# A change to a kernel

A Trainium2 kernel in raw Bass. Each change is traced through the code before it is run; then its result is given, and at the end why.

## The inputs

From the reference program:

~~~python
kernel_name = 'mk_xattn_ffn_d1_seqx_r4_185b08'
~~~

The reference program's inputs, by name, type and shape:

~~~text
x: float32 [8, 512, 256]
ctx_1024: float32 [8, 512, 256]
fside_1xSxS2_0: float32 [1, 512, 512]
mask_BxS2_bk0: bool [8, 512]
L0_xattn_in_proj_w: float32 [768, 256]
L0_xattn_in_proj_b: float32 [768]
L0_xattn_out_proj_w: float32 [256, 256]
L0_xattn_out_proj_b: float32 [256]
L0_ffn_w_gate: float32 [704, 256]
L0_ffn_w_up: float32 [704, 256]
L0_ffn_w_down: float32 [256, 704]
~~~

## The kernel

This version passes the check below. Parts that the changes do not touch are left out, as marked.

~~~python
from contextlib import ExitStack
import concourse.bass as bass
from concourse import mybir
P = 128
F32 = mybir.dt.float32
F32R = mybir.dt.float32r
U32 = mybir.dt.uint32
U8 = mybir.dt.uint8
ALU = mybir.AluOpType
ACT = mybir.ActivationFunctionType
AX = mybir.AxisListType
H, D = 16, 16
# ... lines 13 to 20 left out
def xattn_ffn(nc, x, ctx, bias, mask, w_in, b_in, w_out, b_out, w_gate, w_up, w_down, out):
    B, S, E = x.shape
    I = w_gate.shape[0]
    NT = S // P
    EC = E // P
# ... lines 26 to 37 left out
    RING = 13
# ... lines 39 to 44 left out
    with cx:
        def sb(name, shape, dt=F32):
            return cx.enter_context(nc.sbuf_tensor(name, shape, dt))
        def sem(name):
            return cx.enter_context(nc.semaphore(name))
        ident = sb("ident", [P, P])
# ... lines 51 to 70 left out
        prob = cut(RING, S)
# ... lines 72 to 76 left out
        ctx_n = cut(NT, E)
        xnT = cut(EC, S)
# ... lines 79 to 81 left out
        vv = cut(EC, SC, 8 * VW + 2 * D - VW + 1)
        v_hold = cut(SC, 8, D)
        O_sb = cut(S)
        O_n = cut(NT, E)
        oT = cut(EC, S)
        at_w_dn = used[0]
        w_dnT = cut(IC, E)
        w_outT = cut(EC, E)
        bv_bc = cut(E)
# ... lines 91 to 100 stand in the diff
        rstd = sb("rstd", [P, NT])
        stats2 = sb("stats2", [P, 2, 6])
        mean_var_b = sb("mean_var_b", [P, NT, 2])
        neg_ident = sb("neg_ident", [P, P], F32R)
        var_eps2 = sb("var_eps2", [P, NT])
        mask_u8 = sb("mask_u8", [P, S], U8)
# ... lines 107 to 112 stand in the diff
        GU = 2 * I
        w_gu_high = stack[:, (2 * N_OCT - 3) % SLOTS, :, :, :].rearrange("p x k s -> p (x k s)")[:, 0:EC * GU].rearrange("p (c n) -> p c n", c=EC)
        kv_hl = sb("kv_hl", [P, 4 * EC * S], F32R)
        ctxT_high, ctxT_low, w_kv_high, w_kv_low = (
            kv_hl[:, i * EC * S:(i + 1) * EC * S].rearrange("p (c s) -> p c s", c=EC) for i in range(4))
        assert 2 * E == S and EC * GU <= 4 * EC * S
        w_gu_low = kv_hl[:, 0:EC * GU].rearrange("p (c n) -> p c n", c=EC)
# ... lines 120 to 160 left out
        psum = cx.enter_context(nc.psum_tensor("psum", [P, 8, 512], F32))
        ps_score, ps_O = psum[:, 0:3, :], psum[:, 6, :]
        ps_T = (psum[:, 3, :], psum[:, 7, :])
        M0, M1 = psum[:, 4, :], psum[:, 5, :]
        DRAIN_T = [psum[:, (0, 2, 1)[i % 3], :] for i in range(8)]
# ... lines 166 to 168 left out
        x0_in, xnext_in, xrest_in, x2_in, w_in_sem, w_out_sem, ctx_in, mask_in, small_in = (
            sem(n) for n in ("x0_in", "xnext_in", "xrest_in", "x2_in", "w_in", "w_out", "ctx_in", "mask_in", "small_in"))
# ... lines 171 to 174 left out
        wT_ready, wk_high, wk_low = sem("wT_ready"), sem("wk_high"), sem("wk_low")
        wv_high, wv_low = sem("wv_high"), sem("wv_low")
        woT_ready, woT_taken = sem("woT_ready"), sem("woT_taken")
# ... lines 178 to 186 left out
        k_ready, k_taken = sem("k_ready"), sem("k_taken")
        v_ready, v_taken, v_moved = sem("v_ready"), sem("v_taken"), sem("v_moved")
        o_ready, o_taken = sem("o_ready"), sem("o_taken")
        q_high, q_low = sem("q_high"), sem("q_low")
# ... lines 191 to 196 stand in the diff
        stats_step, meanvar_ready = sem("stats_step"), sem("meanvar_ready")
        vareps_step, rstd_ready = sem("vareps_step"), sem("rstd_ready")
        xn_ready = sem("xn_ready")
        xbo_ready = sem("xbo_ready")
# ... lines 201 to 222 left out
        def wait(eng, s, value):
            if isinstance(value, int) and value <= 0:
                return
            eng.wait_ge(s, value)
# ... lines 227 to 229 left out
        def plain(eng):
            eng.sem_inc(waited, 1)
# ... lines 232 to 256 left out
        WEIGHTS_AT = {8: (0, M0), 10: (1, M0), 12: (2, M0), 16: (3, M1), 21: (4, M0), 23: (5, M0), 25: (6, M0), 28: (7, M1),
# ... lines 258 to 266 left out
        def ffn_loop(eng, step, start=-2):
# ... lines 268 to 273 left out
            with eng.Fori(lo // UNROLL, hi // UNROLL) as group:
# ... lines 275 to 279 left out
            return not isinstance(m, int) or 0 <= m < ROWS
        def one(m):
            return bass.ds(m, 1)
        def blocks(a):
# ... lines 284 to 298 stand in the diff
            sp.dma_start(ctx_n[:, :, :], ctx_v[:, 0]).then_inc(ctx_in, 16)
            w_in_v = w_in.rearrange("(c p) e -> p c e", p=P)
            sp.dma_start(w_nat[:, 0:4, :], w_in_v[:, 0:4, :]).then_inc(w_in_sem, 16)
            with nc.allow_non_contiguous_dma(reason="biases, 4 bytes a row"):
                sp.dma_start(b_qk[:, :], b_in[0:2 * E].rearrange("(c p) -> p c", p=P)).then_inc(small_in, 16)
            sp.dma_start(bv_bc, b_in[2 * E:3 * E].rearrange("(o e) -> o e", o=1).to_broadcast([P, E])).then_inc(small_in, 16)
            sp.dma_start(bo_bc, b_out.rearrange("(o e) -> o e", o=1).to_broadcast([P, E])).then_inc(small_in, 16)
            sp.dma_start(mask_u8[:, :], mask[0:1, :].to_broadcast([P, S])).then_inc(mask_in, 16)
            for tt in range(NT):
                sp.dma_start(bias_m[:, tt, :], bias_v[:, tt, :]).then_inc(bias_in[tt], 16)
            sp.dma_start(w_nat[:, 4:6, :], w_in_v[:, 4:6, :]).then_inc(w_out_sem, 16)
            sp.dma_start(w_nat[:, 6:8, :], w_out.rearrange("(c p) e -> p c e", p=P)).then_inc(w_out_sem, 16)
# ... lines 311 to 325 left out
            def planes_of(m, qk, high_low, ready, done, split):
                for part in range(2):
                    wait(sp, ready[part], m + 1)
                    for i in split[part]:
                        sp.dma_start(planes[:, qk, i], high_low[:, part, :].bitcast(F32)).then_inc(done, 16)
            def planes_q(m):
                planes_of(m, 0, q_hl, (q_high, q_low), q_plane, ((0, 1), (2,)))
            def planes_k(m):
                planes_of(m, 1, k_hl, (k_high, k_low), k_plane, ((0, 2), (1,)))
            heads = planes.rearrange("(x r) k i d s -> r k (i d) x s", r=2)
            def stack_quad(m, h, qk):
                slot = (2 * m + h) % SLOTS
                for r in range(2):
                    sp.dma_start(stack[64 * r:64 * r + 48, slot, :, 2 if qk else r, :].bitcast(F32),
                                 heads[r, qk, :, 2 * h:2 * h + 2]).then_inc(stacked[slot], 16)
            def stack_octet(m):
                wait(sp, q_plane, 48 * (m + 1))
                wait(sp, k_plane, 48 * (m + 1))
                for h in range(2):
                    wait(sp, score_ready, STEPS * (2 * m + h - SLOTS + 1))
# ... lines 346 to 368 stand in the diff
            planes_free(0)
            planes_q(1)
            def bias_again(b, tt):
                sp.wait_ge(biased, b * 2 * TILES + TILES + 2 * (8 + 2 * tt + 2))
                sp.dma_start(bias_m[:, tt, :], bias_v[:, tt, :]).then_inc(bias_in[tt], 16)
            def body(b):
                last = is_last(b)
                planes_k(2 * b + 1)
                if last:
                    sp.wait_ge(k_low, N_OCT)
                    weights_in(range(5, 6))
                stack_octet(2 * b + 1)
                if not last:
                    wait(sp, maskneg_ready, b + 1)
                    sp.dma_start(mask_u8[:, :], mask[one(b + 1), :].to_broadcast([P, S])).then_inc(mask_in, 16)
                if is_first(b):
                    sp.dma_start(x1[:, 3 * NT:ROWS, :], x_v[:, 3 * NT:ROWS, :]).then_inc(xrest_in, 16)
                if not last:
# ... lines 387 to 400 left out
                    if not has_next2(b):
                        sp.wait_ge(q_ready, N_OCT)
                        sp.wait_ge(q_low, N_OCT)
# ... lines 404 to 418 left out
        def _(pool):
            pool.memset(ident[:, :], 0.0).then_inc(const_step, 1)
# ... lines 421 to 425 left out
            def rstd_of(bp):
                pool.wait_ge(meanvar_ready, 4 * (bp + 1))
                pool.tensor_tensor(var_eps[:, :], mean_var[:, :, 1], eps_t[:, :], ALU.add).then_inc(vareps_step, 1)
                pool.wait_ge(vareps_step, bp + 1)
                pool.tensor_tensor(rstd[:, :], var_eps[:, :], neg_half[:, :], ALU.pow).then_inc(rstd_ready, 1)
            def rstd2_of(b):
                pool.wait_ge(meanvar2_ready, 4 * (b + 1))
                pool.tensor_tensor(var_eps2[:, :], mean_var_b[:, :, 1], eps_t[:, :], ALU.add).then_inc(vareps2_step, 1)
# ... lines 434 to 436 left out
            def add_bo(bp, half):
                pool.wait_ge(xn_ready, 4 * (bp + 1))
                rows = x1[:, bass.ds(bp * NT + 2 * half, 2), :]
                pool.tensor_tensor(rows, rows, bo_bc.unsqueeze(1).to_broadcast([P, 2, E]), ALU.add).then_inc(xbo_ready, 1)
            def low_q(m):
                pool.wait_ge(q_high, m + 1)
                pool.tensor_tensor(ql, q32, qh.bitcast(F32), ALU.subtract).then_inc(q_low, 1)
            def low_k(m):
                pool.wait_ge(k_high, m + 1)
                pool.tensor_tensor(kl, k32, kh.bitcast(F32), ALU.subtract).then_inc(k_low, 1)
            def bias_of(b, tt):
                pool.wait_ge(maskneg_ready, b + 1)
                pool.wait_ge(bias_in[tt], 16 * (b + 1))
                pool.tensor_tensor(bias_m[:, tt, :], bias_m[:, tt, :], mask_neg, ALU.add).then_inc(bias_ready, 1)
            def move_v(b):
                pool.wait_ge(v_taken, 2 * b + 2)
                wait(pool, pv_ready, 8 * b)
                dst = vv[:, 1, :, 0:8 * VW].rearrange("p c (h m) -> p c h m", m=VW)[:, :, :, 0:D]
                bv = bv_bc[:, P:2 * P].rearrange("p (h d) -> p h d", d=D)
                pool.tensor_tensor(dst, v_hold, bv.unsqueeze(1).to_broadcast([P, SC, 8, D]), ALU.add).then_inc(v_moved, 1)
            def less_max(n, s, r):
                slot = (TILES * n + 2 * s + r) % RING
                pool.wait_ge(biased, TILES * n + 2 * s + r + 1)
                pool.tensor_tensor(prob[:, slot, :], prob[:, slot, :], neg_max[:, slot:slot + 1].to_broadcast([P, S]),
                                   ALU.subtract).then_inc(less_pool, 1)
            def weights_scale(z):
                pool.wait_ge(gw_max, z + 1)
                wait(pool, gw_q, z - 3)
                pool.tensor_scalar(w_s[:, z % 4, :], w_am[:, z % 4, :], -1.0 / 6.0, -MIN_SCALE, ALU.mult, ALU.min)
                pool.tensor_scalar(w_r[:, z % 4, :], w_am[:, z % 4, :], TIE_DOWN / 6.0, MIN_SCALE, ALU.mult, ALU.max).then_inc(gw_scaled, 1)
            def weights_piece(z):
# ... lines 468 to 489 stand in the diff
                    n, o, s = place(b, S_)
                    for r in range(2):
                        if not by_act(n, s, r):
                            less_max(n, s, r)
                    if S_ == 5 and first:
                        low_q(1)
                    if S_ == (6 if first else 1):
# ... lines 497 to 504 stand in the diff
                        rstd_of(b + 2)
                    if S_ == 13 and not last:
                        low_q(2 * b + 2)
                    if S_ == 17 and not last:
                        low_k(2 * b + 2)
                    if S_ in ((24, 26) if first else (19, 21)) and has_next2(b):
                        add_bo(b + 2, S_ // 26 if first else S_ // 20)
                    if S_ == 26 and not first:
# ... lines 513 to 523 left out
            def step(n, par):
# ... lines 525 to 532 left out
                pool.tensor_tensor(blocks(f_hq[:, par, 0:I]), blocks(f_hu), spread(f_s[:, 1 - par, 0:NHB], NHB),
                                   ALU.mult).then_inc(fhq_ready, 1)
            ffn_loop(pool, step)
        @block.scalar
        def _(act):
            def maskneg(b):
                act.wait_ge(mask_in, 16 * (b + 1))
                wait(act, bias_ready, 4 * b)
                act.activation(mask_neg, mask_u8[:, :], ACT.Copy, scale=MASKED).then_inc(maskneg_ready, 1)
            def take_tx(bp, i, src):
                act.wait_ge(tx_ready, 2 * bp + i + 1)
                act.activation(xnT[:, i, :], src, ACT.Copy).then_inc(tx_taken, 1)
            def take_tc(bp, i, src):
                act.wait_ge(tc_ready, 2 * bp + i + 1)
                act.activation(ctxT_high[:, i, :], src, ACT.Copy).then_inc(tc_taken, 1)
            def take_q(m, o, src):
                act.wait_ge(q_ready, m + 1)
                wait(act, q_low, m)
                act.activation(q32, src, ACT.Identity, bias=b_q4[:, o:o + 1], scale=SCALE).then_inc(q_taken, 1)
            def take_k(m, o, src):
                act.wait_ge(k_ready, m + 1)
                wait(act, k_low, m)
                act.activation(k32, src, ACT.Identity, bias=b_qk[:, EC + o:EC + o + 1]).then_inc(k_taken, 1)
            def take_O(n, h):
                act.wait_ge(pv_ready, 4 * n + 2 * h + 2)
                wait(act, ot_ready, 2 * n + h)
                act.activation(O_sb, ps_O, ACT.Copy).then_inc(O_taken, 1)
            def take_oT(m, o, src):
                act.wait_ge(oT_ready, m + 1)
                wait(act, o_ready, m - o)
                act.activation(oT[:, o, :], src, ACT.Copy).then_inc(oT_taken, 1)
            def weights_abs(z):
                act.wait_ge(gw_mul, z + 1)
                wait(act, gw_y, z if z < 3 else z - 1)
                act.activation(wt(z), wq(z), ACT.Abs, scale=PULL).then_inc(gw_abs, 1)
            def take_weights(z, bank):
# ... lines 569 to 571 left out
                if g < 2:
                    act.wait_ge(score_ready, TILES * (N_OCT - 1))
                    cols = min(2 * P, I - m * P)
                    act.activation(w_gu_high[:, :, g * I + m * P:g * I + m * P + cols], src[:, :, 0:cols], ACT.Copy).then_inc(gwT_taken, 1)
                elif m < IC - 2:
                    act.activation(w_dnT[:, m:m + 2, :], src, ACT.Copy).then_inc(gwT_taken, 1)
                else:
                    act.activation(w_dnT[:, m, :], src[:, 0, :], ACT.Copy)
                    act.activation(w_dnT[0:ILAST, m + 1, :], src[0:ILAST, 1, :], ACT.Copy).then_inc(gwT_taken, 1)
            def exp_tile(n, s, r):
                u, (h, kk, tt) = s // 4, parts(s)
# ... lines 583 to 585 left out
                act.activation(probT[:, u % 2, 2 * kk + r, :, (tt % 2) * P:(tt % 2 + 1) * P], src.rearrange("p (c t) -> p c t", c=SC),
                               ACT.Exp, scale=1.0 if by_act(n, s, r) else -1.0).then_inc(exp_ready, 1)
            def less_max(n, s, r):
                slot = (TILES * n + 2 * s + r) % RING
                act.wait_ge(biased, TILES * n + 2 * s + r + 1)
                act.activation(prob[:, slot, :], prob[:, slot, :], ACT.Identity, bias=neg_max[:, slot:slot + 1],
                               scale=-1.0).then_inc(less_act, 1)
            for i in range(2):
                take_tc(0, i, psum[:, 4 + i, :])
            act.wait_ge(wT_ready, 2)
# ... lines 596 to 614 stand in the diff
            def step(b, S_):
                first, last = is_first(b), is_last(b)
                drain = b == B
                if S_ % 8 == 0:
                    n, o, s = place(b, S_ - 16)
                    if exists(n):
                        take_O(n, s // 8)
                n, o, s = place(b, S_ - T_LAG)
                late = exists(n)
# ... lines 624 to 630 stand in the diff
                    if S_ == 10 and not last:
                        take_tc(b + 1, 0, M1)
                    if S_ == 12 and not last:
                        take_q(2 * b + 2, 0, M0)
                    if S_ == 12 and not last:
                        take_tc(b + 1, 1, M1)
                    if S_ == 15 and not first:
                        take_oT(2 * b - 1, 1, M0)
                    if S_ == 16 and not last:
                        take_k(2 * b + 2, 0, M1)
# ... lines 641 to 660 left out
            def x_norm(m, par):
# ... lines 662 to 671 left out
                act.activation(f_xc, x1[:, one(m), :].rearrange("p o e -> p (o e)"), ACT.Identity,
                               bias=neg_mean2[:, one(m)]).then_inc(fxc_ready, 1)
                act.wait_ge(fxc_ready, m + 1)
                wait(act, fxy_ready, m - 1)
                act.activation(f_xn[:, par, :], f_xc, ACT.Copy, scale=rstd2[:, one(m)]).then_inc(fxn_ready, 1)
            def x_high(m, par):
                act.wait_ge(fxT_ready, m + 1)
                wait(act, fgu_ready, m - 1)
                act.activation(f_xqT_high[:, par, :, :], ps_x[:, 0:E].rearrange("p (c t) -> p c t", c=EC),
                               ACT.Copy).then_inc(fxT_taken, 1)
            def x_low(m, par):
                act.wait_ge(fxlow_made, m + 1)
                act.activation(f_xqT_low[:, par, :, :], ps_x[:, 0:E].rearrange("p (c t) -> p c t", c=EC),
                               ACT.Copy).then_inc(fxlow_ready, 1)
            def x_abs(m, par):
                act.wait_ge(fxy_ready, m + 1)
                wait(act, fxd_ready, m)
                act.activation(f_xa, f_xy[:, par, :], ACT.Abs, scale=PULL).then_inc(fxa_ready, 1)
            def ffn_step(n, par):
                m = n - 3
                if live(m):
                    act.wait_ge(fhT_ready, m + 1)
                    wait(act, fdn_ready, m - 1)
                    act.activation(f_hqT[:, 1 - par, :, :].rearrange("p c t -> p (c t)"), ps_h[:, 0:IC * P], ACT.Copy).then_inc(fhT_taken, 1)
# ... lines 696 to 706 left out
                if live(m):
                    act.wait_ge(fhy_ready, m + 1)
                    wait(act, fhd_ready, m)
                    act.activation(f_ha, f_hy[:, 1 - par, :], ACT.Abs, scale=PULL).then_inc(fha_ready, 1)
# ... lines 711 to 729 left out
        def _(dve):
# ... lines 731 to 739 left out
            def layernorm_apply(bp, tiles):
                dve.wait_ge(rstd_ready, bp + 1)
                dve.wait_ge(meanvar_ready, 4 * bp + 4)
                wait(dve, tx_ready, 2 * bp)
                for tt in tiles:
                    dve.tensor_scalar(xn[:, tt, :], x1[:, one(bp * NT + tt), :].rearrange("p o e -> p (o e)"), mean_var[:, tt, 0:1],
                                      rstd[:, tt:tt + 1], ALU.subtract, ALU.mult).then_inc(xn_ready, 1)
            def high_q(m):
                dve.wait_ge(q_taken, m + 1)
                wait(dve, q_plane, 48 * m)
                dve.tensor_copy(qh, q32).then_inc(q_high, 1)
            def high_k(m):
                dve.wait_ge(k_taken, m + 1)
                wait(dve, k_plane, 48 * m)
                dve.tensor_copy(kh, k32).then_inc(k_high, 1)
            def low_tc(bp, i, bank):
                dve.wait_ge(tc_taken, 2 * bp + i + 1)
                dve.tensor_tensor(ctxT_low[:, i, :], bank, ctxT_high[:, i, :].bitcast(F32), ALU.subtract).then_inc(tc_low, 1)
# ... lines 758 to 766 left out
            def normalise(m, o, h, src):
                quad = 2 * m + h
                dve.wait_ge(ot_ready, quad + 1)
                v = src.rearrange("p (t j m) -> p t j m", t=NT, j=4)
                dve.reciprocal(inv_sum[:, :, :], v[:, :, :, D]).then_inc(inv_ready, 1)
                dve.wait_ge(inv_ready, quad + 1)
                col = o * P + h * 4 * D
                dve.tensor_tensor(O_n[:, :, col:col + 4 * D].rearrange("p t (j d) -> p t j d", d=D), v[:, :, :, 0:D],
                                  inv_sum[:, :, :].unsqueeze(3).to_broadcast([P, NT, 4, D]), ALU.mult).then_inc(ot_taken, 1)
            def take_out(b, i, src):
                dve.wait_ge(o_ready, 2 * b + i + 1)
                dve.wait_ge(xbo_ready, 2 * (b + 1))
                rows = x1[:, bass.ds(b * NT + 2 * i, 2), :].rearrange("p t e -> p (t e)")
                dve.tensor_tensor(rows, src, rows, ALU.add).then_inc(o_taken, 1)
            def out_stats(b, i):
# ... lines 782 to 789 left out
                if i == 1:
                    dve.wait_ge(meanvar2_ready, 4 * (b + 1))
                    dve.tensor_scalar(neg_mean2[:, bass.ds(b * NT, NT)], mean_var_b[:, :, 0], -1.0, None, ALU.mult).then_inc(mv2_copied, 1)
            def weights_low(z, bank):
# ... lines 794 to 798 left out
                dve.tensor_tensor(w_gu_low[:, :, c0:c0 + cols], bank.rearrange("p (c n) -> p c n", c=2)[:, :, 0:cols],
                                  w_gu_high[:, :, c0:c0 + cols].bitcast(F32), ALU.subtract).then_inc(gw_low, 1)
            def weights_max(z):
                dve.wait_ge(g_in[z % 6], loads_of(z))
                wait(dve, gw_scaled, z - 3)
                dve.tensor_reduce(w_am[:, z % 4, :], wq(z).rearrange("p (n k) -> p n k", k=BLOCK), op=ALU.max, axis=AX.X,
                                  apply_absolute_value=True).then_inc(gw_max, 1)
            def weights_over(z):
# ... lines 807 to 810 left out
                dve.tensor_tensor(v, v, w_r[:, z % 4, :].unsqueeze(2).to_broadcast([P, WPC // BLOCK, BLOCK]), ALU.mult).then_inc(gw_mul, 1)
            def weights_round(z):
                y = wq(z)
                dve.wait_ge(gw_abs, z + 1)
                dve.scalar_tensor_tensor(y, wt(z), MAGIC, y, ALU.max, ALU.add).then_inc(gw_up, 1)
                dve.wait_ge(gw_up, z + 1)
# ... lines 817 to 822 stand in the diff
            for i in range(2):
                low_tc(0, i, psum[:, 4 + i, :])
# ... lines 825 to 842 stand in the diff
                h, kk, tt = parts(s)
                t = TILES * n + 2 * s + r
                slot = (TILES * n + 2 * s + r) % RING
                dve.wait_ge(score_ready, t + 1)
                if o == 0 and s < 8:
                    dve.wait_ge(bias_ready, 4 * b + tt + 1)
                wait(dve, T_ready, t - RING + 1)
                dve.tensor_tensor_reduce(out=prob[:, slot, :], in0=ps_score[:, SCORE_BANK[2 * S_ + r], :], in1=bias_m[:, tt, :], scale=-1.0,
                                         scalar=BIG, op0=ALU.add, op1=ALU.min,
                                         accum_out=neg_max[:, slot:slot + 1]).then_inc(biased, 1)
            def body(b):
                first, last = is_first(b), is_last(b)
# ... lines 855 to 861 stand in the diff
                    if S_ == 3 and not first:
                        normalise(2 * b - 1, 1, 0, M1)
                    if S_ in (4, 8):
                        take_v(b, S_ // 4 - 1, (M0, M1)[S_ // 4 - 1])
                    if S_ == (11 if last else 13) and not first:
                        normalise(2 * b - 1, 1, 1, M1 if last else M0)
                    if S_ == 13 and not last:
                        high_q(2 * b + 2)
                    if S_ == 17 and not last:
                        high_k(2 * b + 2)
                    if S_ in (19, 27):
                        normalise(2 * b, 0, S_ // 27, M1)
                    if S_ in (20, 24) and not first:
                        take_out(b - 1, S_ // 24, (M0, M1)[S_ // 24])
# ... lines 876 to 881 stand in the diff
                        stats_at, apply_at = ((15, 16, 17, 18), (21, 22)) if first else ((5, 6, 7, 9), (14, 15))
                        if b < 2 and S_ == stats_at[0]:
                            dve.wait_ge((x2_in, xrest_in)[b], 16)
                        if S_ in stats_at:
                            layernorm_stats(b + 2, [stats_at.index(S_)])
                        if S_ in apply_at:
                            i = 2 * apply_at.index(S_)
                            layernorm_apply(b + 2, (i, i + 1))
                    if S_ in (21, 25) and not first:
# ... lines 891 to 901 left out
            def step(n, par):
# ... lines 903 to 905 left out
                if live(mh):
# ... lines 907 to 909 left out
                    dve.tensor_tensor(f_h, f_sil[:, 1 - par, :], ps_gu[:, I:2 * I], ALU.mult).then_inc(fh_ready, 1)
# ... lines 911 to 914 left out
                if live(mh):
                    dve.wait_ge(fh_ready, mh + 1)
                    dve.tensor_reduce(ps_am[:, 0:NHB], blocks(f_h), op=ALU.max, axis=AX.X, apply_absolute_value=True).then_inc(fhm_ready, 1)
                if live(mt):
                    dve.wait_ge(fxa_ready, mt + 1)
                    dve.scalar_tensor_tensor(f_xt, f_xa, MAGIC, f_xy[:, 1 - par, :], ALU.max, ALU.add).then_inc(fxu_ready, 1)
                if lo < hi:
# ... lines 922 to 928 left out
                    dve.tensor_scalar(f_r[:, lo:hi], ps_am[:, lo:hi], TIE_DOWN / 6.0, MIN_SCALE, ALU.mult, ALU.max).then_inc(fsr_ready, 1)
                if live(mt):
                    dve.wait_ge(fxu_ready, mt + 1)
                    dve.scalar_tensor_tensor(f_xt, f_xa, MAGIC, f_xt, ALU.max, ALU.subtract).then_inc(fxd_ready, 1)
# ... lines 933 to 935 left out
                if live(mt):
                    dve.wait_ge(fxd_ready, mt + 1)
                    wait(dve, fxT_ready, mt - 1)
                    dve.tensor_tensor(blocks(f_xq[:, 1 - par, :]), blocks(f_xt), spread(f_s[:, 1 - par, NHB:NHB + NXB], NXB),
                                      ALU.mult).then_inc(fxq_ready, 1)
                if live(mo):
# ... lines 942 to 944 left out
                    dve.tensor_tensor(f_out[:, par, :], ps_y[:, par, :], x1[:, one(mo), :].rearrange("p o e -> p (o e)"),
                                      ALU.add).then_inc(fout_ready, 1)
                if live(m2):
                    dve.wait_ge(fha_ready, m2 + 1)
                    wait(dve, fhq_ready, m2)
                    dve.scalar_tensor_tensor(f_hu, f_ha, MAGIC, f_hy[:, par, :], ALU.max, ALU.add).then_inc(fhu_ready, 1)
                if live(mx):
# ... lines 952 to 954 left out
                    dve.tensor_tensor(blocks(f_xy[:, par, :]), blocks(f_xn[:, par, :]), spread(f_r[:, NHB:NHB + NXB], NXB),
                                      ALU.mult).then_inc(fxy_ready, 1)
                if live(m2):
                    dve.wait_ge(fhu_ready, m2 + 1)
                    dve.scalar_tensor_tensor(f_hu, f_ha, MAGIC, f_hu, ALU.max, ALU.subtract).then_inc(fhd_ready, 1)
                if live(mh):
                    dve.wait_ge(fr_ready, n + 3)
                    wait(dve, fha_ready, mh - 1)
                    dve.tensor_tensor(blocks(f_hy[:, 1 - par, :]), blocks(f_h), spread(f_r[:, 0:NHB], NHB), ALU.mult).then_inc(fhy_ready, 1)
# ... lines 964 to 974 left out
        def _(pe):
            def transposes(out_, in_):
                return pe.transpose(out_, in_, ident[:, :])
# ... lines 978 to 987 left out
            def make_qk(which, o, piece, bank, ready):
                if which == 0:
                    h, c = piece // 2, piece % 2
                    cols = slice(h * 2 * P, (h + 1) * 2 * P)
                    last = pe.matmul(bank[:, cols], w_qT[:, c, o * P:(o + 1) * P], xnT[:, c, cols], start=c == 0, stop=c == EC - 1)
                else:
                    for j in ((0, 1), (2,), (3, 4), (5,))[piece]:
                        c = j // 3
                        w, y = ((w_kv_high, ctxT_high), (w_kv_high, ctxT_low), (w_kv_low, ctxT_high))[j % 3]
                        last = pe.matmul(bank, w[:, c, o * P:(o + 1) * P], y[:, c, :], start=j == 0, stop=j == 5)
                if piece == 3:
                    last.then_inc(ready, 1)
# ... lines 1000 to 1008 left out
            def make_ot(quad, bank):
                pe.wait_ge(O_taken, quad + 1)
# ... lines 1011 to 1025 left out
            def make_weights(z, bank):
# ... lines 1027 to 1029 left out
                for c in range(2):
                    for i in range(2):
                        rows = min(P, I - (m + i) * P)
                        if g < 2:
                            last = pe.transpose(bank[:, c * 2 * P + i * P:c * 2 * P + i * P + rows],
                                                nat[0:rows, i, c * P:(c + 1) * P], ident[0:rows, 0:rows])
                        else:
                            last = pe.transpose(bank[0:rows, i * 2 * P + c * P:i * 2 * P + (c + 1) * P],
                                                nat[:, c, i * P:i * P + rows], ident[:, :])
                last.then_inc(gwT_ready, 1)
            def weights_free(z):
                pe.wait_ge(gwT_taken, z + 1)
                wait(pe, gw_low, lows_of(z + 1))
            def scores(b, S_, r):
                n, o, s = place(b, S_)
# ... lines 1045 to 1051 stand in the diff
                          stack[:, quad % SLOTS, kk, 2, :], start=True, stop=True).then_inc(score_ready, 1)
            def transpose_tile(b, S_, r):
                n, o, s = place(b, S_ - T_LAG)
                if not exists(n):
                    return
                t = TILES * n + 2 * s + r
                bank = ps_T[r]
                if b == B:
                    i = 2 * S_ + r
                    bank = DRAIN_T[i]
# ... lines 1062 to 1071 left out
            def values(b, S_):
# ... lines 1073 to 1076 left out
                h, half = u // 2, u % 2
# ... lines 1078 to 1088 left out
                for j in range(4):
                    col = (4 * h + j) * VW
                    last = pe.matmul(ps_O[32 * j:32 * j + 32, half * 2 * P:(half + 1) * 2 * P], vv[:, o, c, col:col + 2 * D],
# ... lines 1092 to 1094 left out
            def heavy(b, S_, pos):
                first, last = is_first(b), is_last(b)
                w, piece = S_ // 4, S_ % 4
                if w == 3:
                    if last or piece < 2:
                        return
                    piece = 2 * (piece - 2) + pos
                    if piece == 0:
                        pe.wait_ge(tc_low, 2 * b + 4)
                    make_qk(1, 0, piece, M1, k_ready)
                    return
                if pos:
                    return
                if w == 0:
# ... lines 1109 to 1114 stand in the diff
                    make_v(0, piece, M0)
                elif w == 1:
                    if piece == 0:
                        if first:
                            pe.wait_ge(k_taken, 2)
                        else:
                            pe.wait_ge(ot_taken, 4 * b - 1)
                    make_v(1, piece, M1)
                elif w == 2 and not last:
                    if piece == 0:
                        pe.wait_ge(tx_taken, 2 * b + 4)
                    make_qk(0, 0, piece, M0, q_ready)
                elif w == 4 and not first:
# ... lines 1128 to 1130 left out
                elif w == 5 and not first:
                    if piece == 0:
                        pe.wait_ge(ot_taken, 4 * b + 1)
                    make_out(1, piece, M1)
                elif w == 6 and not last:
                    if piece == 0:
                        if first:
                            pe.wait_ge(q_taken, 3)
                        else:
                            pe.wait_ge(o_taken, 2 * b - 1)
                    make_qk(0, 1, piece, M0, q_ready)
                elif w == 7 and not last:
                    if piece == 0:
                        pe.wait_ge(ot_taken, 4 * b + 2)
# ... lines 1145 to 1150 stand in the diff
                if S_ in (5, 6) and not last:
                    if S_ == 5:
                        pe.wait_ge(v_taken, 2 * b + 1)
                    else:
                        pe.wait_ge(tx_taken, 2 * b + 3)
                    make_tx(b + 1, S_ - 5, M0)
                if S_ == 9 and not last:
                    pe.wait_ge(v_taken, 2 * b + 2)
                    make_tc(b + 1, 0, M1)
                if S_ == 11 and not last:
                    pe.wait_ge(tc_low, 2 * b + 3)
                    make_tc(b + 1, 1, M1)
                if S_ == (10 if last else 12) and not first:
# ... lines 1164 to 1172 left out
                if S_ == 18:
                    if last:
                        weights_free(3)
                    else:
                        pe.wait_ge(k_taken, 2 * b + 3)
# ... lines 1178 to 1190 left out
                if last and S_ in WEIGHTS_AT:
                    z, bank = WEIGHTS_AT[S_]
# ... lines 1193 to 1200 left out
                    elif z == 8:
# ... lines 1202 to 1204 left out
                    make_weights(z, bank)
            pe.wait_ge(ident_ready, 1)
            pe.wait_ge(ctx_in, 16)
            for i in range(2):
                make_tc(0, i, psum[:, 4 + i, :])
            pe.wait_ge(w_in_sem, 16)
            for c in range(EC):
                for m in range(4):
                    last = transposes(psum[:, c, m * P:(m + 1) * P], w_nat[:, m, c * P:(c + 1) * P])
# ... lines 1214 to 1240 stand in the diff
                    transpose_tile(b, S_, 0)
                    heavy(b, S_, 0)
                    scores(b, S_, 1)
                    transpose_tile(b, S_, 1)
# ... lines 1245 to 1336 left out
~~~

## The check

Each version is built for the chip and then run in the instruction-level simulator with its race detector on. The run must end, and the outputs must be finite and agree with the reference within bounds. A version can fail by a data race, a semaphore race, a deadlock, NaN or inf, wrong values, a read of memory that it has not written, or a refusal by the build. The simulator fills memory that was never written with NaN and refuses most reads of bytes that still belong to an earlier tile.

## Change 1, to the kernel above

~~~diff
--- before.py
+++ after.py
@@ -91,10 +91,15 @@
         bo_bc = cut(E)
         w_qT = att[:, at_w_dn:at_w_dn + EC * E].rearrange("p (c e) -> p c e", c=EC)
         w_nat = probT.rearrange("p a b c d -> p (a b c d)")[:, 0:8 * E].rearrange("p (c e) -> p c e", c=8)
+        k_rest = prob[:, RING - 2:RING, :]
+        sel = k_rest[:, 0, 0:2 * P].rearrange("p (x m) -> p x m", x=2)
         neg_max = sb("neg_max", [P, RING])
         inv_sum = sb("inv_sum", [P, NT, 4])
         b_qk = sb("b_qk", [P, 4])
         b_q4 = sb("b_q4", [P, EC])
+        row_is = sb("row_is", [P, 4])
+        k_low_row, k_sign = row_is[:, 1:2], sb("k_sign", [P, 1])
+        b_k4, b_k4_low = sb("b_k4", [P, 2]), sb("b_k4_low", [P, 2])
         stats = sb("stats", [P, NT, 6])
         mean_var = sb("mean_var", [P, NT, 2])
         var_eps = sb("var_eps", [P, NT])
@@ -107,6 +112,7 @@
         q_hl = sb("q_hl", [P, 2, S], F32R)
         k_hl = sb("k_hl", [P, 2, S], F32R)
         qh, ql, kh, kl = q_hl[:, 0, :], q_hl[:, 1, :], k_hl[:, 0, :], k_hl[:, 1, :]
+        w_first_k = k_hl.rearrange("p a (x c m) -> p a x c m", x=2, c=EC)
         SLOTS = 3
         stack = sb("stack", [P, SLOTS, 2, 3, S], F32R)
         planes = nc.dram_tensor("qk_planes", [8, 2, 3, D, S], F32, kind="Internal").ap()
@@ -191,6 +197,10 @@
         k_high, k_low = sem("k_high"), sem("k_low")
         stacked = [sem(f"stacked{i}") for i in range(SLOTS)]
         stack_zero, stack_zero2 = sem("stack_zero"), sem("stack_zero2")
+        first_in = [sem(f"first_in{i}") for i in range(2)]
+        sel_made, wf_high, wf_low = sem("sel_made"), sem("wf_high"), sem("wf_low")
+        rows_step, bk_made, bk_ready = sem("rows_step"), sem("bk_made"), sem("bk_ready")
+        kp_ready, kp_high, kp_rest, kp_stacked = sem("kp_ready"), sem("kp_high"), sem("kp_rest"), sem("kp_stacked")
         q_plane, k_plane = sem("q_plane"), sem("k_plane")
         bias_ready = sem("bias_ready")
         maskneg_ready = sem("maskneg_ready")
@@ -284,15 +294,21 @@
             return a.rearrange("p (n k) -> p n k", k=BLOCK)
         def spread(a, n):
             return a.unsqueeze(2).to_broadcast([P, n, BLOCK])
-        def first_rows(eng, qk, part, rows):
+        def first_rows(eng, kk, part, rows):
             for i in rows:
-                for kk in range(2):
-                    for r in range(2):
-                        head = 2 * kk + r
-                        eng.dma_start(stack[64 * r + D * i:64 * r + D * (i + 1), 0, kk, 2 if qk else r, :].bitcast(F32),
-                                      (q_hl, k_hl)[qk][D * head:D * (head + 1), part, :].bitcast(F32)).then_inc(stacked[0], 16)
+                for r in range(2):
+                    head = 2 * kk + r
+                    eng.dma_start(stack[64 * r + D * i:64 * r + D * (i + 1), 0, kk, r, :].bitcast(F32),
+                                  q_hl[D * head:D * (head + 1), part, :].bitcast(F32)).then_inc(first_in[kk], 16)
+        def first_quad_in(eng):
+            for kk in range(2):
+                eng.wait_ge(first_in[kk], 96)
         def stacked_count(quad):
-            return 64 * (quad // SLOTS + 1) + (320 if quad % SLOTS == 0 else 0)
+            return 64 * (quad // SLOTS + (1 if quad % SLOTS else 0))
+        def stack_rows(a, kk):
+            return a[:, 2 * D * kk:2 * D * (kk + 1)].rearrange("p (r d) -> p r d", r=2).unsqueeze(2).to_broadcast([P, 2, 4, D])
+        def in_rows(a):
+            return a.rearrange("p (r i d) -> p r i d", r=2, i=4)
         @block.sync
         def _(sp):
             sp.dma_start(x1[:, 0:NT, :], x_v[:, 0:NT, :]).then_inc(x0_in, 16)
@@ -346,23 +362,24 @@
                     for qk in range(2):
                         stack_quad(m, h, qk)
             def planes_free(m):
-                for h in range(2):
+                if m == 0:
+                    first_quad_in(sp)
+                for h in range(0 if m else 1, 2):
                     sp.wait_ge(stacked[(2 * m + h) % SLOTS], stacked_count(2 * m + h))
             def ctx_of(bp):
                 sp.dma_start(ctx_n[:, :, :], ctx_v[:, one(bp)].rearrange("p o t e -> p (o t) e")).then_inc(ctx_in, 16)
             sp.dma_start(x1[:, NT:2 * NT, :], x_v[:, NT:2 * NT, :]).then_inc(xnext_in, 16)
-            sp.wait_ge(k_high, 1)
+            sp.wait_ge(q_high, 1)
             sp.wait_ge(stack_zero, 1)
-            first_rows(sp, 1, 0, (0, 2))
-            sp.wait_ge(q_high, 1)
-            first_rows(sp, 0, 0, (0, 1))
+            for kk in range(2):
+                first_rows(sp, kk, 0, (0, 1))
+            planes_q(0)
             planes_k(0)
-            planes_q(0)
+            sp.wait_ge(q_plane, 48)
+            sp.wait_ge(stack_zero2, 2)
+            stack_quad(0, 1, 0)
             sp.wait_ge(k_plane, 48)
-            sp.wait_ge(stack_zero2, 2)
             stack_quad(0, 1, 1)
-            sp.wait_ge(q_plane, 48)
-            stack_quad(0, 1, 0)
             sp.wait_ge(tc_ready, 2)
             ctx_of(1)
             sp.dma_start(x1[:, 2 * NT:3 * NT, :], x_v[:, 2 * NT:3 * NT, :]).then_inc(x2_in, 16)
@@ -468,22 +485,20 @@
                 y = wq(z).rearrange("p (n k) -> p n k", k=BLOCK)
                 pool.wait_ge(gw_y, z + 1)
                 pool.tensor_tensor(y, y, w_s[:, z % 4, :].unsqueeze(2).to_broadcast([P, WPC // BLOCK, BLOCK]), ALU.mult).then_inc(gw_q, 1)
-            pool.memset(stack[:, 0, :, :, :].bitcast(F32), 0.0).then_inc(stack_zero, 1)
+            pool.memset(stack[:, 0, :, 0:2, :].bitcast(F32), 0.0).then_inc(stack_zero, 1)
             rstd_of(0)
             pool.memset(vv, 0.0).then_inc(const_step, 1)
             pool.wait_ge(const_step, 4)
             for o in range(EC):
                 pool.memset(vv[:, o, :, 0:8 * VW].rearrange("p c (h m) -> p c h m", m=VW)[:, :, :, D:VW], 1.0).then_inc(vv_zero, 1)
             pool.memset(w_dnT[:, IC - 1, :], 0.0).then_inc(vv_zero, 1)
-            low_k(0)
             low_q(0)
             for tt in range(NT):
                 bias_of(0, tt)
                 if tt == 1:
+                    low_k(0)
                     rstd_of(1)
             pool.wait_ge(small_in, 48)
-            for half in range(2):
-                add_bo(0, half)
             def body(b):
                 first, last = is_first(b), is_last(b)
                 for S_ in range(2 * STEPS):
@@ -497,8 +512,8 @@
                         low_k(2 * b + 1)
                     if S_ in (1, 3) and not first:
                         bias_of(b, 2 + S_ // 2)
-                    if S_ in (6, 7) and first:
-                        add_bo(1, S_ - 6)
+                    if S_ in (6, 7, 10, 11) and first:
+                        add_bo(0 if S_ < 8 else 1, S_ % 4 - 2)
                     if S_ == 9:
                         move_v(b)
                     if S_ == (19 if first else 10) and has_next2(b):
@@ -596,19 +611,32 @@
             for c in range(EC):
                 act.activation(w_qT[:, c, :], psum[:, c, 0:E], ACT.Copy)
                 act.activation(w_kv_high[:, c, 0:E], psum[:, c, E:2 * E], ACT.Copy).then_inc(wk_high, 1)
+            act.wait_ge(wk_high, 2)
+            for kk in range(2):
+                for c in range(EC):
+                    last = act.activation(in_rows(w_first_k[:, 0, kk, c, :]), stack_rows(w_kv_high[:, c, 0:P].bitcast(F32), kk), ACT.Copy)
+                last.then_inc(wf_high, 1)
             for i in range(2):
                 take_tx(0, i, (psum[:, 3, :], psum[:, 7, :])[i])
             maskneg(0)
+            def rest_of_k(kk):
+                act.wait_ge(kp_high, kk + 1)
+                act.activation(k_rest[:, kk, :], stack[:, 0, kk, 2, :].bitcast(F32), ACT.Identity, bias=b_k4_low[:, kk:kk + 1],
+                               scale=k_sign[:, 0:1]).then_inc(kp_rest, 1)
+            act.wait_ge(bk_ready, 1)
+            act.wait_ge(kp_ready, 1)
+            act.activation(stack[:, 0, 0, 2, :], psum[:, 6, :], ACT.Identity, bias=b_k4[:, 0:1]).then_inc(kp_high, 1)
+            rest_of_k(0)
             act.wait_ge(bq_ready, 1)
+            take_q(0, 0, psum[:, 0, :])
+            rest_of_k(1)
+            act.wait_ge(q_low, 1)
+            act.wait_ge(stack_zero, 1)
+            first_rows(act, 0, 1, (2,))
             take_k(0, 0, psum[:, 6, :])
-            take_q(0, 0, psum[:, 0, :])
-            act.wait_ge(k_low, 1)
-            act.wait_ge(stack_zero, 1)
-            first_rows(act, 1, 1, (1,))
-            act.wait_ge(q_low, 1)
-            first_rows(act, 0, 1, (2,))
+            first_rows(act, 1, 1, (2,))
             act.wait_ge(woT_ready, 1)
-            act.activation(w_kv_high[:, :, E:2 * E], psum[:, 1, :].rearrange("p (c e) -> p c e", c=EC), ACT.Copy).then_inc(wv_high, 1)
+            act.activation(w_kv_high[:, :, E:2 * E], psum[:, 7, :].rearrange("p (c e) -> p c e", c=EC), ACT.Copy).then_inc(wv_high, 1)
             act.wait_ge(woT_ready, 2)
             act.activation(w_outT.rearrange("p c e -> p (c e)"), psum[:, 3, :], ACT.Copy).then_inc(woT_taken, 1)
             take_q(1, 1, M0)
@@ -624,7 +652,7 @@
                 if late:
                     exp_tile(n, s, 0)
                 if not drain:
-                    if S_ == 0:
+                    if S_ == (2 if first else 0):
                         take_k(2 * b + 1, 1, M1)
                     if S_ in (6, 7) and not last:
                         take_tx(b + 1, S_ - 6, M0)
@@ -817,6 +845,13 @@
                 dve.scalar_tensor_tensor(y, wt(z), MAGIC, y, ALU.max, ALU.subtract).then_inc(gw_y, 1)
             dve.memset(stack[:, 1, :, :, :].bitcast(F32), 0.0).then_inc(stack_zero2, 1)
             dve.wait_ge(ident_ready, 1)
+            for kk in range(2):
+                dve.tensor_copy(in_rows(sel[:, kk, :]), stack_rows(ident, kk)).then_inc(sel_made, 1)
+            dve.tensor_reduce(row_is[:, :], ident.rearrange("p (r i d) -> p i r d", r=2, i=4), op=ALU.add, axis=AX.XY).then_inc(rows_step, 1)
+            dve.wait_ge(rows_step, 1)
+            dve.tensor_tensor(k_sign[:, :], row_is[:, 0:1], row_is[:, 2:3], ALU.add).then_inc(rows_step, 1)
+            dve.wait_ge(rows_step, 2)
+            dve.tensor_tensor(k_sign[:, :], k_sign[:, :], k_low_row, ALU.subtract).then_inc(rows_step, 1)
             dve.tensor_scalar(neg_ident[:, :], ident[:, :], -1.0, None, ALU.mult).then_inc(neg_ident_ready, 1)
             dve.wait_ge(x0_in, 16)
             layernorm_stats(0, (0, 1, 2, 3))
@@ -825,18 +860,31 @@
             layernorm_apply(0, (0, 1, 2, 3))
             dve.wait_ge(small_in, 48)
             dve.tensor_scalar(b_q4[:, :], b_qk[:, 0:EC], SCALE, None, ALU.mult).then_inc(bq_ready, 1)
+            dve.wait_ge(bk_made, 1)
+            dve.tensor_copy(b_k4[:, :], psum[:, 2, 0:2])
+            dve.wait_ge(rows_step, 3)
+            dve.tensor_scalar(b_k4_low[:, :], psum[:, 2, 0:2], k_low_row, None, ALU.mult).then_inc(bk_ready, 1)
             for c in range(EC):
                 dve.wait_ge(wk_high, c + 1)
                 dve.tensor_tensor(w_kv_low[:, c, 0:E], psum[:, c, E:2 * E], w_kv_high[:, c, 0:E].bitcast(F32), ALU.subtract).then_inc(wk_low, 1)
+            dve.wait_ge(wk_low, 2)
+            for kk in range(2):
+                for c in range(EC):
+                    last = dve.tensor_copy(in_rows(w_first_k[:, 1, kk, c, :]), stack_rows(w_kv_low[:, c, 0:P].bitcast(F32), kk))
+                last.then_inc(wf_low, 1)
             dve.memset(stack[:, 2, :, :, :].bitcast(F32), 0.0).then_inc(stack_zero2, 1)
-            high_k(0)
+            def stack_k(kk, bank):
+                dve.wait_ge(kp_rest, kk + 1)
+                dve.scalar_tensor_tensor(stack[:, 0, kk, 2, :], bank, k_low_row, k_rest[:, kk, :], ALU.mult, ALU.add).then_inc(kp_stacked, 1)
+            stack_k(0, psum[:, 6, :])
             high_q(0)
+            dve.wait_ge(kp_ready, 2)
+            dve.tensor_scalar(stack[:, 0, 1, 2, :], psum[:, 2, :], b_k4[:, 1:2], None, ALU.add).then_inc(kp_high, 1)
+            stack_k(1, psum[:, 2, :])
             dve.wait_ge(xnext_in, 16)
             layernorm_stats(1, (0, 1, 2, 3))
-            dve.wait_ge(wv_high, 1)
-            dve.tensor_tensor(w_kv_low[:, :, E:2 * E], psum[:, 1, :].rearrange("p (c e) -> p c e", c=EC), w_kv_high[:, :, E:2 * E].bitcast(F32),
-                              ALU.subtract).then_inc(wv_low, 1)
-            layernorm_apply(1, (0, 1, 2, 3))
+            high_k(0)
+            dve.wait_ge(kp_stacked, 2)
             dve.wait_ge(vv_zero, EC + 1)
             def less_scores(b, S_, r):
                 n, o, s = place(b, S_)
@@ -855,7 +903,7 @@
                 for S_ in range(2 * STEPS):
                     less_scores(b, S_, 0)
                     if S_ == 5 and first:
-                        dve.wait_ge(stacked[0], stacked_count(0))
+                        first_quad_in(dve)
                         high_q(1)
                     if S_ == (6 if first else 1):
                         high_k(2 * b + 1)
@@ -876,6 +924,12 @@
                     if S_ == 29 and not last:
                         high_q(2 * b + 3)
                     less_scores(b, S_, 1)
+                    if first and S_ == 0:
+                        dve.wait_ge(wv_high, 1)
+                        dve.tensor_tensor(w_kv_low[:, :, E:2 * E], psum[:, 7, :].rearrange("p (c e) -> p c e", c=EC),
+                                          w_kv_high[:, :, E:2 * E].bitcast(F32), ALU.subtract).then_inc(wv_low, 1)
+                    if first and S_ == 4:
+                        layernorm_apply(1, (0, 1, 2, 3))
                     if S_ in (10, 12) and not last:
                         low_tc(b + 1, S_ // 12, M1)
                     if has_next2(b):
@@ -1045,7 +1099,10 @@
                 h, kk, tt = parts(s)
                 quad = 2 * n + h
                 j = 2 * S_ + r
-                if s % 8 == 0 and r == 0:
+                if quad == 0 and s < 2 and r == 0:
+                    pe.wait_ge(first_in[s], 96)
+                    pe.wait_ge(kp_stacked, s + 1)
+                elif s % 8 == 0 and r == 0:
                     pe.wait_ge(stacked[quad % SLOTS], stacked_count(quad))
                 wait(pe, biased, b * 2 * TILES + j - back_of(j) + 1)
                 pe.matmul(ps_score[:, SCORE_BANK[j], :], stack[:, quad % SLOTS, kk, r, tt * P:(tt + 1) * P],
@@ -1109,6 +1166,7 @@
                     if piece == 0:
                         pe.wait_ge(tc_low, 2 * b + 2)
                         if first:
+                            pe.wait_ge(wv_low, 1)
                             pe.wait_ge(q_taken, 2)
                         else:
                             pe.wait_ge(oT_taken, 2 * b - 1)
@@ -1145,6 +1203,12 @@
                     make_qk(1, 1, piece, M1, k_ready)
             def light(b, S_):
                 first, last = is_first(b), is_last(b)
+                if S_ == 1 and first:
+                    for piece in range(4):
+                        make_qk(1, 1, piece, M1, k_ready)
+                if S_ == 3 and first:
+                    pe.wait_ge(woT_taken, 1)
+                    pe.wait_ge(k_taken, 1)
                 if S_ == 2 and not first:
                     pe.wait_ge(k_taken, 2 * b + 2)
                     make_ot(4 * b - 2, M1)
@@ -1214,27 +1278,39 @@
                 last.then_inc(wT_ready, 1)
             for i in range(2):
                 make_tx(0, i, (psum[:, 3, :], psum[:, 7, :])[i])
+            def make_first_k(kk, bank):
+                pe.wait_ge(wf_high, kk + 1)
+                pe.wait_ge(wf_low, kk + 1)
+                for j in range(6):
+                    c = j // 3
+                    w, y = ((0, ctxT_high), (0, ctxT_low), (1, ctxT_high))[j % 3]
+                    last = pe.matmul(bank, w_first_k[:, w, kk, c, :], y[:, c, :], start=j == 0, stop=j == 5)
+                last.then_inc(kp_ready, 1)
+            pe.wait_ge(small_in, 48)
+            pe.wait_ge(sel_made, 2)
+            for kk in range(2):
+                last = pe.matmul(psum[:, 2, kk:kk + 1], sel[:, kk, :], b_qk[:, EC:EC + 1], start=True, stop=True)
+            last.then_inc(bk_made, 1)
             pe.wait_ge(wk_low, 2)
             pe.wait_ge(tc_low, 2)
-            for piece in range(4):
-                make_qk(1, 0, piece, psum[:, 6, :], k_ready)
+            make_first_k(0, psum[:, 6, :])
             pe.wait_ge(tx_taken, 2)
             for piece in range(4):
                 make_qk(0, 0, piece, psum[:, 0, :], q_ready)
+            pe.wait_ge(bk_ready, 1)
+            make_first_k(1, psum[:, 2, :])
+            pe.wait_ge(kp_stacked, 1)
+            for piece in range(4):
+                make_qk(1, 0, piece, psum[:, 6, :], k_ready)
             pe.wait_ge(w_out_sem, 32)
             for g in range(2):
                 for c in range(EC):
                     for m in range(2):
-                        last = transposes(psum[:, 1 + 2 * g, c * E + m * P:c * E + (m + 1) * P], w_nat[:, 4 + 2 * g + m, c * P:(c + 1) * P])
+                        last = transposes(psum[:, (7, 3)[g], c * E + m * P:c * E + (m + 1) * P], w_nat[:, 4 + 2 * g + m, c * P:(c + 1) * P])
                 last.then_inc(woT_ready, 1)
             for piece in range(4):
                 make_qk(0, 1, piece, M0, q_ready)
-            for piece in range(4):
-                make_qk(1, 1, piece, M1, k_ready)
             pe.wait_ge(q_taken, 1)
-            pe.wait_ge(k_taken, 1)
-            pe.wait_ge(woT_taken, 1)
-            pe.wait_ge(wv_low, 1)
             def body(b):
                 for S_ in range(2 * STEPS):
                     scores(b, S_, 0)
~~~

### Trace

1. Hunks in order.
- Buffers: `k_rest` is `prob` slots 11 and 12 (RING = 13); `sel` is the first 256 columns of slot 11; new `row_is`, `k_sign`, `b_k4`, `b_k4_low`.
- `w_first_k` is a view of F32R `k_hl`.
- Eleven new semaphores.
- `first_rows` handles q only and increments `first_in[kk]`; `stacked_count` drops the first-quad term.
- SP: order changed, `planes_free(0)` uses `first_quad_in`.
- Pool: the memset skips plane 2 of slot 0; `low_k(0)` and `add_bo(0, ·)` move later.
- ACT: fills `w_first_k[:, 0]`, writes the stack k plane from bank 6, `rest_of_k`; `wv_high` reads bank 7; `take_k(1)` moves to S_ = 2.
- DVE: `sel`, `row_is`, `k_sign`, `b_k4`, `b_k4_low`, `w_first_k[:, 1]`, `stack_k`; `wv_low` and `layernorm_apply(1)` move into the body.
- PE: new waits in `scores`, `heavy`, `light`; bias matmuls into bank 2; `make_first_k` into banks 6 and 2; v-weight transposes into bank 7; three waits removed.

2. Shapes and counts. `psum[:, c, E:2 * E]` ends the 512 columns, so E = 256, S = 512, EC = 2. `w_first_k` is 2 × (2·2·128), which fits `k_hl`. `first_in[kk]`: SP issues 2 rows × 2 r × 16 = 64, ACT adds 32, total 96 as waited. `stacked_count`: quad 0 gives 0, quad 1 gives 64, quad 2 gives 64, quad 3 gives 64 (slot 0's first `stack_quad` pair, 4 × 16), quad 6 gives 128. The counts agree.

3. Values. `stack_rows` replicates head 2kk + r over four row groups i. `row_is[p, i]` is 1 for p's group, `k_low_row` marks i = 1, `k_sign` is +1, −1, +1, 0. The stack first holds h = round(bank + b). Then `k_rest` = sign·h + b·low_row, and `stack_k` adds bank·low_row: groups 0 and 2 get h, group 1 gets bank + b − h, group 3 gets 0. That matches the old high, low, high, zero layout, and all 128 partitions are written, covering the reduced memset.

4. Bank 2 and `b_k4`. PE writes columns 0:2, `last.then_inc(bk_made, 1)`; the Trainium skill, "TensorE: Matmul & The Clock Gate", states matmuls finish in program order, so one increment covers both. DVE then issues `dve.tensor_copy(b_k4[:, :], psum[:, 2, 0:2])` with no increment, and the next instruction, `tensor_scalar(b_k4_low ...)`, increments `bk_ready`. Three consumers hang on that count: ACT reads `bias=b_k4[:, 0:1]` after `act.wait_ge(bk_ready, 1)`; PE overwrites bank 2 after `pe.wait_ge(bk_ready, 1)`; DVE reads `b_k4[:, 1:2]` later. Does the second instruction's increment cover the copy? The Trainium skill, "PSUM — Partial Sum Buffer", gives VectorE a strict FIFO queue, which is start order; it does not say completion of the later one implies the earlier write landed. The passing code contains increments of this form (`w_qT` copy before `wk_high`, `w_s` before `gw_scaled`), with their consumers partly left out. The DVE self-read follows `dve.wait_ge(kp_ready, 2)`, chained through PE's wait on `bk_ready`, so it rests on the same edge. This remains an open, moderate doubt. The same form covers `wf_high` and `wf_low`.

5. `sel` overwritten by `k_rest[:, 0]`. PE reads `sel` before `make_first_k(0)`; ACT waits `kp_ready` 1, then `kp_high` 1. Closed by matmul order. `prob` slots 11 and 12 are next written by `less_scores` on DVE, behind `dve.wait_ge(kp_stacked, 2)`, which closes it.

6. `kp_high`, two incrementers. ACT adds the first after `kp_ready` 1; DVE adds the second after `stack_k(0)`, which waits `kp_rest` 1, itself after `act.wait_ge(kp_high, 1)`. The value 1 can only come from ACT. No ambiguity.

7. `k_hl` reuse. Writers of `w_first_k`: ACT after `wk_high` 2, DVE after `wk_low` 2. PE's last read signals `kp_ready` 2. `high_k(0)` waits `k_taken` 1, from `take_k(0)`, after `k_ready` 1, whose matmuls follow `make_first_k(1)`. `low_k(0)` waits `k_high` 1. Ordered.

8. Bank 6. ACT reads after `kp_ready` 1, DVE after `kp_rest` 1, PE rewrites after `kp_stacked` 1, ACT `take_k(0)` reads it. The first `ps_O` write comes after `light` S_ = 3 `pe.wait_ge(k_taken, 1)`, provided `values` starts no earlier than step 3; its lag is left out.

9. Banks 0 to 2 as score banks. Bank 0: `pe.wait_ge(q_taken, 1)` is kept. Bank 1: last read by `wk_low`, waited. Bank 2: DVE reads it until `kp_stacked` 2. At S_ = 0, r = 0, PE waits only `kp_stacked` 1; at S_ = 1 it waits 2. Could j = 0 or 1 write bank 2? `SCORE_BANK` is left out. With banks 0 and 1 for j = 0, 1 the S_ = 1 wait closes it. `parts` is also left out; the waits imply kk = s for s < 2.

10. Bank 7 (`ps_T[1]`) and bank 3. The prologue's v-weight transposes into 7 follow `tx_taken` 2. `heavy(0, 0, 0)` waits `wv_low` 1 at piece 0, before `transpose_tile(b, 0, 1)`, so every later bank 7 write is covered. Deadlock? DVE makes `wv_low` after `less_scores(0, 0, 1)`, which waits `score_ready` 2. PE order is `scores(0,0,0)`, `transpose_tile`, `heavy(b, S_, 0)`, `scores(b, S_, 1)`. With w = 0, piece = 0, first true, `heavy(0, 0, 0)` executes `pe.wait_ge(wv_low, 1)` before `scores(0, 0, 1)`.

11. Following that. `less_scores(0, 0, 1)`: t = TILES·n + 2s + r = 1, so `dve.wait_ge(score_ready, 2)`. PE has incremented `score_ready` once, from `scores(0,0,0)`, and the second increment stands behind the wait on `wv_low`. The only `wv_low` increment is the DVE instruction after `less_scores(b, S_, 1)` at `first and S_ == 0`. The printed kernel shows `if piece == 0:` directly under `if w == 0:`: lines 1109 to 1114 are exactly the six old lines of the hunk, with no `not first` guard. `if pos: return` does not fire for pos = 0. `place(0, 0)` is left out, but both engines call it alike, and the new `quad == 0 and s < 2` waits show s = 0 at the start. PE waits on DVE, DVE waits on PE: the cycle holds on every schedule.

12. Before the cycle. `wv_high` needs `woT_ready` 1, given in the prologue; ACT reaches it after `q_low` 1 and `k_ready` 1, both obtainable. DVE's `high_k(0)` and the first `less_scores` (`bias_ready` 1) pass. No earlier stall. Operands: each new DVE instruction has one PSUM tensor input; F32R outputs of ACT and DVE resemble existing ones; the 5-D rank is not exceeded (partition plus three dims). A one-column fp32 matmul is new, and the Trainium skill does not say it is refused.

13. Weighing. The cycle `wv_low` ↔ `score_ready` 2 at b = 0, S_ = 0 is certain. The race doubts of steps 4 and 9 would arise earlier but are only possible; a build refusal is a lesser possibility. The forecast is a deadlock with PE stuck at `pe.wait_ge(wv_low, 1)` and DVE at `score_ready` 2.

Verdict before the run: it deadlocks (chance of passing: 4 in 100).

### Result

The version deadlocked.

~~~text
DeadlockException: Deadlock detected!
simulate(): machine quiescent with 17 timeline(s) still parked — deadlock:
  core 0 I-100: parked on SemWait { wait: SyncWait { sync_type: semaphore, id: 152, ant_name: Some("q_high"), wait_mode: sem_ge_imm, wait_value: Some(2), wait_reg: None }, receive_overhead_ns: 0 }
  core 0 I-1764: parked on SemWait { wait: SyncWait { sync_type: semaphore, id: 145, ant_name: Some("k_ready"), wait_mode: sem_ge_imm, wait_value: Some(2), wait_reg: None }, receive_overhead_ns: 4 }
  core 0 I-4669: parked on SemWait { wait: SyncWait { sync_type: semaphore, id: 125, ant_name: Some("score_ready"), wait_mode: sem_ge_imm, wait_value: Some(2), wait_reg: None }, receive_overhead_ns: 11 }
  core 0 I-707: parked on SemWait { wait: SyncWait { sync_type: semaphore, id: 126, ant_name: Some("biased"), wait_mode: sem_ge_imm, wait_value: Some(2), wait_reg: None }, receive_overhead_ns: 35 }
[cut]
~~~

## Trying a fix

Steps 10 and 11 found it: the `score_ready` wait for 2 is DVE's `less_scores(0, 0, 1)`, ahead of the only `wv_low` increment. The cut list omits PE's parked `wv_low` wait. The DVE subtraction must precede that call, since `make_v` needs its result.

~~~diff
--- before.py
+++ after.py
@@ -903,4 +903,8 @@
                 for S_ in range(2 * STEPS):
                     less_scores(b, S_, 0)
+                    if first and S_ == 0:
+                        dve.wait_ge(wv_high, 1)
+                        dve.tensor_tensor(w_kv_low[:, :, E:2 * E], psum[:, 7, :].rearrange("p (c e) -> p c e", c=EC),
+                                          w_kv_high[:, :, E:2 * E].bitcast(F32), ALU.subtract).then_inc(wv_low, 1)
                     if S_ == 5 and first:
                         first_quad_in(dve)
@@ -925,8 +929,4 @@
                         high_q(2 * b + 3)
                     less_scores(b, S_, 1)
-                    if first and S_ == 0:
-                        dve.wait_ge(wv_high, 1)
-                        dve.tensor_tensor(w_kv_low[:, :, E:2 * E], psum[:, 7, :].rearrange("p (c e) -> p c e", c=EC),
-                                          w_kv_high[:, :, E:2 * E].bitcast(F32), ALU.subtract).then_inc(wv_low, 1)
                     if first and S_ == 4:
                         layernorm_apply(1, (0, 1, 2, 3))
~~~

The subtraction now needs `score_ready` 1, not 2, and `wv_high` 1, both available before PE blocks, so PE reaches `scores(0, 0, 1)`. Counts and space stay the same, and bank 7 is still read before its first tile transpose. The remaining risk is a second fault that the stall hid: the unseen `SCORE_BANK`, `T_LAG` and `values` lag decide whether banks 2, 3 and 6 are free in time. A pass is more likely than not. Chance of passing: 80 in 100.

The patched version passed the check.

The run confirms that the cycle is gone and that no second fault showed. It was not run on a chip. The patch cures the fault: the subtraction still runs in the body, but ahead of tile 1's `less_scores`. "must precede that call" is too strong: only the cycle has to open. "both available before PE blocks" is false: `wv_high` can arrive later, though PE has issued all it needs.

## Why change 1 failed

The rule comes from the code: an engine does not pass a `wait_ge` until the count is met, so a cycle of waits never opens. Before the change, DVE made `wv_low` in its prologue, ahead of any score wait, and PE waited for it before its `body`.

A chip would hang too (not run): the Trainium skill, "Debugging Trainium Hangs", names unsatisfiable semaphore waits as a cause.

The trace in hindsight. Steps 10 and 11 decided it, by the real cause.

Step 1 is false in "Eleven new semaphores": there are twelve (2 `first_in`, then 3, 3 and 4). Step 12 is false in saying that each new DVE instruction has one PSUM tensor input: those that make `sel`, `row_is`, `k_sign` and `w_first_k[:, 1]` have none, so at most one is what holds.

Step 12's doubt about a build refusal is settled, since the failing version built and ran. The doubts of step 4 (`b_k4` copied with no increment) and step 9 (bank 2) concern lines that the patched version keeps. The check accepts them, which settles nothing about the chip.

Step 8 rested on the left-out lag of `values`, step 9 on `SCORE_BANK` and `parts`, and step 11 on `place`.

To carry over. When a producer moves from a prologue into a loop body behind a wait on another engine, find the consumer's wait in that engine's program order. Check, on each trip where both run, that every increment the producer needs from that engine, directly or through another engine, is issued before that wait.
